# A change to a kernel

A Trainium2 kernel in raw Bass. Each change is traced through the code before it is run; then its result is given, and at the end why.

## The inputs

From the reference program:

~~~python
kernel_name = 'mk_lm_tower_d1_tok_ids256_r4_2f75c2'
~~~

The reference program's inputs, by name, type and shape:

~~~text
x: int32 [2, 1024]
L0_tok_emb_byte: float32 [64, 64]
L0_tok_hash_tables: float32 [4, 1024, 64]
L0_tok_Wq: float32 [64, 64]
L0_tok_bq: float32 [64]
L0_tok_conv_w: float32 [64, 1, 4]
L0_tok_conv_b: float32 [64]
L0_tok_Win: float32 [132, 128]
L0_tok_b_in: float32 [128]
L0_tok_Wg: float32 [128, 32]
L0_tok_bg: float32 [32]
L0_tok_Wi: float32 [128, 32]
L0_tok_bi: float32 [32]
L0_tok_Wo: float32 [32, 128]
L0_tok_bo: float32 [128]
L0_tok_ln_g: float32 [128]
L0_tok_ln_b: float32 [128]
L0_tok_mlp_w: float32 [3, 128, 128]
L0_tok_mlp_b: float32 [3, 128]
L0_tok_Wout: float32 [128, 64]
L0_tok_bout: float32 [64]
L0_attn_ln_gamma: float32 [64]
L0_attn_ln_beta: float32 [64]
L0_attn_Wq: float32 [64, 64]
L0_attn_bq: float32 [64]
L0_attn_Wk: float32 [64, 64]
L0_attn_bk: float32 [64]
L0_attn_Wv: float32 [64, 64]
L0_attn_bv: float32 [64]
L0_attn_Wpos: float32 [64, 64]
L0_attn_bpos: float32 [64]
L0_attn_Wo: float32 [64, 64]
L0_attn_bo: float32 [64]
L0_attn_u_bias: float32 [1, 4, 1, 16]
L0_attn_v_bias: float32 [1, 4, 1, 16]
L0_ffn_Wr: float32 [64, 8]
L0_ffn_br: float32 [8]
L0_ffn_W1: float32 [8, 64, 64]
L0_ffn_b1: float32 [8, 64]
L0_ffn_g1: float32 [8, 64]
L0_ffn_be1: float32 [8, 64]
L0_ffn_m1: float32 [8, 64]
L0_ffn_v1: float32 [8, 64]
L0_ffn_W2: float32 [8, 64, 64]
L0_ffn_b2: float32 [8, 64]
L0_ffn_g2: float32 [8, 64]
L0_ffn_be2: float32 [8, 64]
L0_ffn_m2: float32 [8, 64]
L0_ffn_v2: float32 [8, 64]
L0_ffn_Wo: float32 [8, 64, 64]
L0_ffn_bo: float32 [8, 64]
~~~

## The kernel

This version passes the check below. Parts that the changes do not touch are left out, as marked.

~~~python
from contextlib import ExitStack
import numpy as np
import concourse.bass as bass
from concourse import mybir
F32 = mybir.dt.float32
BF16 = mybir.dt.bfloat16
I32 = mybir.dt.int32
U32 = mybir.dt.uint32
ALU = mybir.AluOpType
ACT = mybir.ActivationFunctionType
AX = mybir.AxisListType
P = 128
B, T = 2, 1024
NT = T // P
NC = 2
CT = T // NC
TC = CT // P
V = 64
E = 64
H = 128
SS = 32
NW = 4
WINDOWS = (2, 4, 8, 16)
OFFSETS = (1, 2, 4, 8)
BASE, MOD = 257, 1024
KC = 4
SCH = 32
NQ = 4
QT = T // NQ
QG = QT // SCH
NL = 3
NH, HD = 4, 16
REL = 30
NR = 2 * REL + 1
HALF = 64
LPAD = HALF + 1
PW = 192
WIN = 192
EDGE = 32
NP6 = 96
NE, NPAIR = 8, 4
EPS_LN, EPS_BN = 1e-5, 1e-3
RING = 12
EXPERT_UNITS = tuple(b * NC + c for c in range(NC) for b in range(B))
LAG = 3
QKG = ((0, 0), (0, 1), (1, 0), (0, 2), (2, 0), (1, 1))
UNITS = B * NC
STEPS = 16
EARLY = 4
LAST = UNITS * NPAIR
NORMS = ((0, 1), (2,), (3,))
PROLOGUE = (
    ("windows", 0, 0), ("hidden", 0, 0), ("windows", 0, 1), ("hidden", 0, 1), ("tail", 0, 0), ("tail", 0, 1),
    ("tail", 0, 2), ("windows", 1, 0), ("tail", 0, 3), ("hidden", 1, 0), ("windows", 1, 1), ("tail", 0, 4), ("tail", 0, 5),
    ("tail", 0, 6), ("hidden", 1, 1), ("tail", 0, 7), ("tail", 0, 8), ("setup", 0, 0), ("setup", 0, 1), ("tail", 1, 0),
    ("setup", 0, 2), ("setup", 0, 3), ("tail", 1, 1), ("setup", 0, 4), ("tail", 1, 2), ("setup", 0, 5), ("tail", 1, 3),
    ("setup", 0, 6), ("tail", 1, 4))
SLOT = STEPS * UNITS
BESIDE = {k: (("tail", 1, 5 + k),) for k in range(4)} | {4 + k: (("setup", 1, k),) for k in range(7)} | {
    SLOT - 3: (("norm", 0, 0),), SLOT - 2: (("norm", 0, 1),), SLOT: (("norm", 0, 2),),
    SLOT + 1: (("route", 0, 1),), SLOT + 2: (("route", 0, 2),), SLOT + 3: (("route", 0, 3),),
    SLOT + 4: (("first", 0),), SLOT + 5: (("relu", 0), ("first", 1))} | {
    SLOT + 6 + 2 * g: (("relu", g + 1), ("second", g), *((("third", g - 1),) if g else ())) for g in range(EARLY)} | {
    SLOT + 7 + 2 * g: (("out", g), ("mix", g), ("first", g + 2)) for g in range(EARLY)} | {
    SLOT + 15: (("norm", 1, 0),), SLOT + 16: (("norm", 1, 1),), SLOT + 18: (("norm", 1, 2),)}
EPILOGUE = (
    ("weigh", 3, 6), ("weigh", 3, 7), ("kept", 3), ("relu", 5), ("second", 4), ("third", 3), ("combine", 0), ("out", 4),
    ("mix", 4), ("finish", 3, 0), ("finish", 3, 1), ("first", 6), ("relu", 6), ("second", 5), ("third", 4), ("out", 5),
    ("mix", 5), ("finish", 3, 2), ("finish", 3, 3), ("first", 7), ("relu", 7), ("finish", 3, 4), ("norm", 2, 0),
    ("second", 6), ("third", 5), ("out", 6), ("mix", 6), ("norm", 2, 1), ("first", 8), ("relu", 8), ("second", 7),
    ("out", 7), ("mix", 7), ("third", 6), ("first", 9), ("relu", 9), ("second", 8), ("third", 7), ("combine", 1),
    ("out", 8), ("norm", 2, 2), ("first", 10), ("relu", 10), ("second", 9), ("out", 9), ("route", 1, 1), ("first", 11),
    ("relu", 11), ("second", 10), ("out", 10), ("route", 1, 2), ("first", 12), ("relu", 12), ("second", 11), ("out", 11),
    ("route", 1, 3), *((what, g) for g in range(8, 12) for what in ("mix", "third")), ("combine", 2),
    *(step for g in range(12, LAST) for step in (
        *((("first", g + 1), ("relu", g + 1)) if g + 1 < LAST else ()), ("second", g), ("out", g), ("mix", g),
        *((("third", g - 1),) if g > 12 else ()))),
    ("third", LAST - 1), ("combine", 3))
FINISH = (4, 5, 6, 8, 9)
def order():
    steps = list(PROLOGUE)
    for t in range(STEPS * (UNITS + 1) + LAG):
        if t < STEPS * UNITS:
            steps.append(("maxima", *divmod(t, STEPS)))
        e = t - STEPS - LAG
        if e >= 0:
            steps.append(("exps", *divmod(e, STEPS)))
            u, k = divmod(e - 4, STEPS)
            if u >= 0 and k % 2 == 0:
                steps.append(("weigh", u, k // 2))
            u, k = divmod(e - STEPS, STEPS)
            if u >= 0 and k == 3:
                steps.append(("kept", u))
            if u >= 0 and k in FINISH:
                steps.append(("finish", u, FINISH.index(k)))
        u = (t + 1 - LAG) // STEPS - 1
        if t == STEPS * (u + 1) + LAG - 1 and 0 <= u < UNITS:
            steps.append(("rows", u))
        steps += BESIDE.get(t, ())
    return (*steps, *EPILOGUE)
def tower_bank(b):
    return 0 if b else 4
def max_bank(u):
    return 0 if u else 4
def f2_bank(g):
    return 2 if g < 12 or g % 2 else 6
def norm_units(i):
    return range(NC) if i < B else NORMS[i - B]
def normed(i):
    return sum(len(norm_units(k)) for k in range(i))
def constants():
    power = [1]
    for _ in range(max(WINDOWS) - 1):
        power.append(power[-1] * BASE % MOD)
    band = np.zeros((P, 2, NW, P), np.float32)
    for k, w in enumerate(WINDOWS):
        for j in range(w):
            for t in range(P):
                src = t - j
                band[src % P, 0 if src >= 0 else 1, k, t] = power[j]
    n = np.arange(NR, dtype=np.float32)[:, None]
    div = np.exp(np.arange(0, E, 2, dtype=np.float32) * np.float32(-np.log(10000.0) / E)).astype(np.float32)
    ang = n * div
    enc = np.stack([np.sin(ang), np.cos(ang)], axis=-1).reshape(NR, E).astype(np.float32)
    heads = (np.arange(E)[:, None] // HD == np.arange(NH)[None, :]).astype(np.float32)
    start = (np.arange(QT) % SCH == 0).astype(np.float32)
    pair = (np.arange(NE)[:, None, None] == 2 * np.arange(NPAIR)[None, :, None] + np.arange(P)[None, None, :] // E)
    return {
        "band": band.reshape(P, -1),
        "ident": np.eye(P, dtype=np.float32),
        "encT": np.ascontiguousarray(enc.T),
        "heads": heads,
        "start": np.broadcast_to(start, (P, QT)).copy(),
        "pair": pair.astype(np.float32).reshape(NE, NPAIR * P),
        "iota": np.arange(P, dtype=np.float32)[:, None],
    }
PACK128 = (("mlp", NL * H), ("wg", SS), ("wi", SS), ("wout", E), ("wo4", H), ("fwo", NPAIR * E), ("start", QT))
PACK64 = (("winh", H), ("aqk", 2 * E), ("av", E), ("wpos", E), ("encT", NR), ("ao", E), ("wr", NE), ("w1", NE * E),
          ("heads", NH))
COLS = (("b_in", 1), ("ln_g", 1), ("ln_b", 1), ("mlp_b", NL), ("bg", 1), ("bi", 1), ("conv_b", 1), ("gamma", 1),
        ("beta", 1), ("bqk", 1), ("u", 1), ("v", 1), ("bpos", 1), ("bo", 1), ("convw", KC // 2), ("f1", 5 * NPAIR), ("f2", 5 * NPAIR))
ROWS = (("bq", E), ("bout", E), ("bv", E), ("ao_b", E), ("br", NE))
def spans(pack):
    at, out = 0, {}
    for name, n in pack:
        out[name] = (at, at + n)
        at += n
    return out, at
S128, N128 = spans(PACK128)
S64, N64 = spans(PACK64)
SCOL, NCOL = spans(COLS)
SROW, NROW = spans(ROWS)
def tower(nc, a):
    with ExitStack() as ctx:
        def sb(name, shape, dt=F32):
            return ctx.enter_context(nc.sbuf_tensor(name, shape, dt))
        made = {}
        def sem(name):
            if name not in made:
                made[name] = ctx.enter_context(nc.semaphore(name))
            return made[name]
        ps = ctx.enter_context(nc.psum_tensor("ps", [P, 8, 512], F32))
        bank = [ps[:, i, :] for i in range(8)]
        w128, w64, cols, rows = sb("w128", [P, N128]), sb("w64", [P, N64]), sb("cols", [P, NCOL]), sb("rows", [P, NROW])
        ident, band = sb("ident", [P, P]), sb("band", [P, 2, NW, P])
        emb3 = sb("emb3", [E, V + H + E])
        iota, pair = sb("iota", [P, 1]), sb("pair", [P, NPAIR, P])
        xi, xf = sb("xi", [B * NT, P], I32), sb("xf", [B * NT, P])
        xcol = sb("xcol", [P, B, NT + 1])
        hi32 = sb("hi32", [P, NW, B * NT], I32)
        idx = sb("idx", [P, NW, B * NT], I32)
        prob = sb("prob", [P, RING, CT])
        probf = prob[:].rearrange("p r t -> p (r t)")
        emb = probf[:, 0:B * NT * NW * E].rearrange("p (n k e) -> p n k e", k=NW, e=E)
        onehot = probf[0:V + NW, B * NT * NW * E:B * NT * NW * E + B * T]
        gtab = sb("gtab", [V + NW, H])
        qtab = sb("qtab", [V, E])
        cdiag = sb("cdiag", [P, KC // 2, E])
        posb = sb("posb", [P, NH, NR])
        prod = sb("prod", [P, TC, NW, E])
        sc, sm = sb("sc", [P, TC, NW]), sb("sm", [P, TC])
        hf = sb("hf", [P, TC, E])
        hfT = sb("hfT", [P, B, KC - 1 + T])
        cf = sb("cf", [E, CT])
        hT = sb("hT", [H, B * T])
        scan = sb("scan", [P, 6, QT])
        th, ga, gd, d0, d1, cum = (scan[:, i, :] for i in range(6))
        nstart = sb("nstart", [P, QT])
        cw, aw = sb("cw", [P, QT]), sb("aw", [P, QT])
        ends = sb("ends", [P, 2, QG])
        endsf = sb("endsf", [SS, NQ, 2, QG])
        carry = sb("carry", [SS, 1 + NQ * QG])
        carryq = sb("carryq", [P, QG])
        bnc, bns = sb("bnc", [P, NC, TC, 6]), sb("bns", [P, NC, TC, 2])
        rs, rt, rv = sb("rs", [P, NT]), sb("rt", [P, NT]), sb("rv", [P, NT])
        xn = sb("xn", [P, NC, TC, H])
        act_s = sb("act_s", [H, NC, CT])
        qsc, qbi, vbi, bgh = sb("qsc", [P, 1]), sb("qbi", [P, 1]), sb("vbi", [E, 1]), sb("bgh", [P, 1])
        htok = sb("htok", [P, B * NT, E])
        prodf = prod[:].rearrange("p n k e -> p (n k e)")
        la, lb = (prodf[:, i * NT * E:(i + 1) * NT * E].rearrange("p (n e) -> p n e", e=E) for i in range(2))
        lc = sb("lc", [P, NT])
        states = band[:].rearrange("p a k t -> p (a k t)")
        lnT = sb("lnT", [P, B * T])[:]
        qk32 = act_s[:].rearrange("p c t -> p (c t)")
        hfTf = hfT[:].rearrange("p b t -> p (b t)")
        qv, wT = hfTf[:, 0:T], hfTf[:, T:2 * T]
        fin = hT[:, 0:B * NT * E].rearrange("p (n e) -> p n e", e=E)
        ctxs, ctxT = hT[:, B * NT * E:B * NT * E + CT], hT[0:E, B * NT * E + CT:B * NT * E + 2 * CT]
        part = [sb(f"part{i}", [P, T], BF16) for i in range(3)]
        qst, kst = sb("qst", [P, B, NH, T], BF16), sb("kst", [P, B, NH, T], BF16)
        vt = sb("vt", [P, B, NT, NH, 32])
        pad = probf.rearrange("p (c n h w) -> p c n h w", c=NC, n=TC, h=NH)
        bias = sb("bias", [P, B, NT, NH, WIN])
        pend = sb("pend", [P, B, NT, NH, 2])
        mx = sb("mx", [P, B, NT, NH, 3])
        junk = sb("junk", [P, 2, WIN], BF16)
        tv = sb("tv", [P, 3, TC, NH])
        tr = sb("tr", [P, 3, TC, NH])
        tp = sb("tp", [P, 3, 3, TC, NH], BF16)
        identb = sb("identb", [P, P], BF16)
        den = sb("den", [P, TC, NH])
        xnf = xn[:].rearrange("p c n h -> p (c n h)")
        ctxn = xnf[:, 0:TC * E].rearrange("p (n e) -> p n e", e=E)
        rw = xnf[:, TC * E:TC * (E + NE)].rearrange("p (n e) -> p n e", e=NE)
        rwf = rw.rearrange("p n e -> p (n e)")
        w2bd = scan[:, 0:2, :].rearrange("p a (b t) -> p (a b) t", t=P)
        fsc, fbi = sb("fsc", [P, 2, NPAIR]), sb("fbi", [P, 2, NPAIR])
        bo8 = sb("bo8", [NE, E])
        rwm = sb("rwm", [P, TC])
        ff = [bias[:, b, 0:TC].rearrange("p n h w -> p (n h w)")[:, k * CT:(k + 1) * CT] for b in range(B)
              for k in range(TC * NH * WIN // CT)]
        f1, f3 = ff[0:2], ff[6:6 + NPAIR]
        f2 = (ff[2], ff[3], act_s[:, 0, :], act_s[:, 1, :])
        wbc = ((ff[4], ff[5], ff[10], ff[11]), [sb(f"wbc1_{p}", [P, CT])[:] for p in range(NPAIR)])
        spare = bias[:, 1].rearrange("p n h w -> p (n h w)").bitcast(I32)
        xrep, xsh = spare[0:V + NW, 0:B * T], spare[0:V + NW, B * T:2 * B * T]
        def c128(name):
            return w128[:, S128[name][0]:S128[name][1]]
        def c64(name, n=E):
            return w64[0:n, S64[name][0]:S64[name][1]]
        def col(name, i=0, n=P):
            return cols[0:n, SCOL[name][0] + i:SCOL[name][0] + i + 1]
        def row(name, *mid):
            r = rows[:, SROW[name][0]:SROW[name][1]]
            for k in mid:
                r = r.rearrange("p (o n) -> p o n", o=1).to_broadcast([P, k, r.shape[-1]])
            return r
        def padding(c, at, to, of):
            rows_ = pad[:, c].rearrange("p n h w -> p (n h) w")
            return rows_[:, :, at:to], rows_[:, :, of:of + 1].to_broadcast([P, TC * NH, to - at])
# ... lines 252 to 255 left out
            def load(name, dst, src):
                sp.dma_start(dst, src).then_inc(sem(name), 16)
# ... lines 258 to 280 left out
                def stack(parts):
                    for i in parts:
                        sp.wait_ge(sem(f"part_out{i}"), 16 * (b + 1))
                        for g, pair_ in enumerate(QKG):
                            for side, st in enumerate((qst, kst)):
                                if pair_[side] == i:
                                    load(f"stacked{b}", st[HD * g:HD * g + HD, b, :, :],
                                         a["parts"][b, i, side].rearrange("h d t -> d h t"))
# ... lines 289 to 312 left out
        def _(pool):
            def after(ins, name, n):
                ins.then_inc(sem(name), 1)
                pool.wait_ge(sem(name), n)
# ... lines 317 to 328 left out
            after(nc.gpsimd.memset(kst[NP6:P, :, :, :], 1.0), "st_set", 1)
            after(nc.gpsimd.memset(vt[:, :, :, :, HD:32], 0.0), "vt_zero", 1)
            after(nc.gpsimd.memset(vt[:, :, :, :, HD:HD + 1], 1.0), "st_set", 2)
            after(nc.gpsimd.memset(mx[:], -3.0e38), "st_set", 3)
            n_corners = 0
# ... lines 334 to 345 left out
        def _(act):
            def af(out, in_, func, done, **kw):
                nc.scalar.activation(out, in_, func, **kw).then_inc(sem(done), 1)
            act.wait_ge(sem("ld_w"), 16 * 4)
            def windows(b, c):
                i = b * NC + c
                act.wait_ge(sem("sc_shift"), i + 1)
                af(sc[:].rearrange("p n k -> p (n k)"), sc[:].rearrange("p n k -> p (n k)"), ACT.Exp, "sc_exp",
                   scale=E ** -0.5)
# ... lines 355 to 392 left out
            def square(i):
                act.wait_ge(sem("centered"), i + 1)
                n = len(norm_units(i)) * TC
                af(lb[:, 0:n].rearrange("p n e -> p (n e)"), la[:, 0:n].rearrange("p n e -> p (n e)"), ACT.Square,
                   "squared")
# ... lines 398 to 428 left out
            def exps(u, j):
                if u == 0 and j == 0:
                    act.wait_ge(sem("corners"), 2 * UNITS)
                    for c in range(NC):
                        act.wait_ge(sem(f"skew_out{c}"), 16 * B)
                for e in (2 * (STEPS * u + j), 2 * (STEPS * u + j) + 1):
                    act.wait_ge(sem("pe_s"), e + 1)
                    if e >= RING:
                        act.wait_ge(sem("pe_pv"), (e - RING) // NH + 1)
                    af(prob[:, e % RING, :], bank[4 + e % 2], ACT.Exp, "exp")
            def rows(u):
                act.wait_ge(sem("pe_rows"), u + 1)
                c, b = divmod(u, B)
                for h in range(NH):
                    af(qst[NP6:NP6 + 9, b, h, c * CT:(c + 1) * CT], bank[6][32 * h:32 * h + 9, :], ACT.Copy, "rows_in")
            def kept(u):
                act.wait_ge(sem("pe_pv"), NT * (u + 1))
                if u:
                    act.wait_ge(sem("pe_ctx"), u)
                af(ctxs, bank[7], ACT.Copy, "ctxs")
            def finish(u, k):
                if k == 2:
                    act.wait_ge(sem("pe_ctxnT"), u + 1)
                    af(ctxT, bank[6][0:E, :], ACT.Copy, "ctxT")
            def norm_step(j, k):
                if k == 0:
                    square(B + j)
                elif k == 2:
                    for m, u in enumerate(NORMS[j]):
                        act.wait_ge(sem("pe_lnT"), normed(B + j) + m + 1)
                        c, b = divmod(u, B)
                        t0 = b * T + c * CT
                        af(lnT[0:E, t0:t0 + CT], bank[6 if j else m][0:E, :], ACT.Copy, "lnT")
            def route(c, k):
                if k == 1:
                    act.wait_ge(sem("rw_shift"), c + 1)
                    af(rwf, rwf, ACT.Exp, "rw_exp")
                elif k == 2:
                    act.wait_ge(sem("pe_wT"), c + 1)
                    af(wT[0:NE, c * CT:(c + 1) * CT], bank[4 * c + 3][0:NE, :], ACT.Copy, "wT")
                elif k == 3:
                    for p in range(NPAIR):
                        act.wait_ge(sem("pe_wbc"), c * NPAIR + p + 1)
                        af(wbc[c][p], bank[4 * c + p % 2], ACT.Copy, "wbc")
            def first_activation(g):
                p = g % NPAIR
                if g == 0:
                    act.wait_ge(sem("fcols"), 1)
                act.wait_ge(sem("pe_f1"), g + 1)
                if g >= 2:
                    act.wait_ge(sem("pe_f2"), g - 1)
                af(f1[g % 2], bank[g % 2], ACT.Relu, "f1", scale=fsc[:, 0, p:p + 1], bias=fbi[:, 0, p:p + 1])
            def second_activation(g):
                p = g % NPAIR
                act.wait_ge(sem("pe_f2"), g + 1)
                if g >= 4:
                    act.wait_ge(sem("f3"), g - 3)
                af(f2[g % 4], bank[f2_bank(g)], ACT.Relu, "f2", scale=fsc[:, 1, p:p + 1], bias=fbi[:, 1, p:p + 1])
            steps = {"windows": windows, "hidden": hidden, "tail": tail, "setup": setup, "exps": exps, "rows": rows,
                     "kept": kept, "finish": finish, "norm": norm_step, "route": route, "relu": first_activation,
                     "out": second_activation}
            for what, *at in order():
# ... lines 491 to 493 left out
        def _(dve):
            n_chain = [0]
            v = nc.vector
            def link(ins):
                n_chain[0] += 1
                ins.then_inc(sem("dve_chain"), 1)
                dve.wait_ge(sem("dve_chain"), n_chain[0])
            def rsqrt(x, n):
                y, t = rs[:, 0:n], rt[:, 0:n]
                link(v.tensor_scalar(t.bitcast(I32), x.bitcast(I32), 1, None, ALU.logical_shift_right))
                link(v.tensor_scalar(y.bitcast(I32), t.bitcast(I32), -1.0, float(0x5F3759DF), ALU.mult, ALU.add))
                for _ in range(3):
                    link(v.scalar_tensor_tensor(t, y, -0.5, y, ALU.mult, ALU.mult))
                    link(v.tensor_tensor(t, t, x, ALU.mult))
                    link(v.scalar_tensor_tensor(y, t, 1.5, y, ALU.add, ALU.mult))
# ... lines 509 to 648 left out
            def views(i):
                m = len(norm_units(i))
                return (m * TC, la[:, 0:m * TC].rearrange("p (b n) e -> p b n e", b=m),
                        lc[:, 0:m * TC].rearrange("p (b n) -> p b n", b=m),
                        lambda x: x[:, 0:m * TC].rearrange("p (b n o) -> p b n o", b=m, o=1).to_broadcast([P, m, TC, E]))
            def center(i, h):
                n, la4, lc2, over = views(i)
                if i:
                    dve.wait_ge(sem("pe_lnT"), normed(i))
                link(v.tensor_reduce(lc2, h, AX.X, ALU.add))
                link(v.tensor_scalar(lc[:, 0:n], lc[:, 0:n], 1.0 / E, None, ALU.mult))
                v.tensor_tensor(la4, h, over(lc), ALU.subtract).then_inc(sem("centered"), 1)
            def scale(i, twice):
                dve.wait_ge(sem("squared"), i + 1)
                dve.wait_ge(sem("centered"), i + 1)
                n, la4, _, over = views(i)
                link(v.tensor_reduce(lc[:, 0:n], lb[:, 0:n], AX.X, ALU.add))
                x = rv[:, 0:n]
                if twice:
                    link(v.tensor_scalar(x, lc[:, 0:n], (1.0 + EPS_LN) / E, EPS_LN + EPS_LN ** 2, ALU.mult, ALU.add))
                else:
                    link(v.tensor_scalar(x, lc[:, 0:n], 1.0 / E, EPS_LN, ALU.mult, ALU.add))
                rsqrt(x, n)
                v.tensor_tensor(la4, la4, over(rs), ALU.mult).then_inc(sem("ln"), 1)
            def setup(b, k):
# ... lines 674 to 678 left out
                elif k == 4:
# ... lines 680 to 689 left out
                    dve.wait_ge(sem("st_set"), 3)
                    v.tensor_tensor(vt[:, b, :, :, 0:HD], bank[tower_bank(b) + 2].rearrange("p (n h d) -> p n h d", n=NT, h=NH),
                                    rows[:, SROW["bv"][0]:SROW["bv"][1]].rearrange("p (o h d) -> p o h d", o=1, h=NH)
                                    .to_broadcast([P, NT, NH, HD]), ALU.add).then_inc(sem("vt"), 1)
                elif k == 5:
                    dve.wait_ge(sem("pe_far"), b + 1)
                    v.tensor_copy(pend[:, b].rearrange("p n h f -> p (n h f)"), bank[tower_bank(b) + 3][:, 0:NT * NH * 2]
                                  ).then_inc(sem("far"), 1)
            def region_max(u, j):
                c, b = divmod(u, B)
                if j == 0:
                    dve.wait_ge(sem(f"biased{b * NC + c}"), 16 * 2)
# ... lines 702 to 721 left out
            def max_rows(u):
                c, b = divmod(u, B)
                ns = slice(c * TC, (c + 1) * TC)
                far, m3 = pend[:, b, ns], mx[:, b, ns]
# ... lines 726 to 739 left out
            def normalize(u):
                dve.wait_ge(sem("pe_ctx"), u + 1)
                t4 = bank[6].rearrange("p (n h d) -> p n h d", n=TC, h=NH)
                link(v.reciprocal(den[:], t4[:, :, :, HD]))
                for n in range(TC):
                    v.tensor_tensor(ctxn[:, n].rearrange("p (h d) -> p h d", h=NH), t4[:, n, :, 0:HD],
                                    den[:, n].rearrange("p (h o) -> p h o", o=1).to_broadcast([P, NH, HD]),
                                    ALU.mult).then_inc(sem("ctxn"), 1)
            def residual(u):
                c, b = divmod(u, B)
                h = htok[:, (b * NC + c) * TC:(b * NC + c + 1) * TC, :]
                link(v.tensor_tensor(h, h, row("ao_b", TC), ALU.add))
                dve.wait_ge(sem("pe_ao"), u + 1)
                v.tensor_tensor(h, h, bank[6][:, 0:TC * E].rearrange("p (n e) -> p n e", n=TC), ALU.add
                                ).then_inc(sem("htok"), 1)
            def finish(u, k):
                if k == 1:
                    normalize(u)
                elif k == 4:
                    residual(u)
            def norm_step(j, k):
                if k == 0:
                    units = NORMS[j]
                    c, b = divmod(units[0], B)
                    dve.wait_ge(sem("htok"), B + units[-1] + 1)
                    h = htok[:].rearrange("p (b m) e -> p b m e", b=B)[:, b:b + len(units), c * TC:(c + 1) * TC, :]
                    center(B + j, h)
                elif k == 1:
                    scale(B + j, False)
            def route(c, k):
                if k == 1:
                    dve.wait_ge(sem("pe_r"), c + 1)
# ... lines 772 to 782 left out
            def combine(e):
                u = EXPERT_UNITS[e]
                dve.wait_ge(sem("pe_f3"), NPAIR * (e + 1))
                v.tensor_tensor(fin[:, u * TC:(u + 1) * TC, :], htok[:, u * TC:(u + 1) * TC, :],
                                bank[3][:, 0:TC * E].rearrange("p (n e) -> p n e", n=TC), ALU.add
                                ).then_inc(sem("fin"), 1)
            def mix(g):
                e, p = divmod(g, NPAIR)
                dve.wait_ge(sem("wbc"), NPAIR * (e // B) + p + 1)
                dve.wait_ge(sem("f2"), g + 1)
                if e:
                    dve.wait_ge(sem("pe_f3"), g - NPAIR + 1)
                v.tensor_tensor(f3[p], f2[g % 4], wbc[e // B][p], ALU.mult).then_inc(sem("f3"), 1)
            steps = {"windows": windows, "tail": tail, "setup": setup, "maxima": region_max, "finish": finish,
                     "norm": norm_step, "route": route, "mix": mix, "combine": combine}
            for what, *at in order():
                if what in steps:
                    steps[what](*at)
        @block.tensor
        def _(pe):
            mm = nc.tensor.matmul
            def tr_(out, in_, n=P):
                return nc.tensor.transpose(out, in_, ident[0:n, 0:n])
            pe.wait_ge(sem("ld_ident"), 16)
            pe.wait_ge(sem("xf"), 1)
            tr_(bank[0][:, 0:B * NT], xf[:], B * NT).then_inc(sem("pe_x"), 1)
            pe.wait_ge(sem("ld_band"), 16)
            pe.wait_ge(sem("xcol"), 1)
            for k in range(NW):
                o = bank[1][:, k * B * NT:(k + 1) * B * NT].rearrange("p (b n) -> p b n", b=B)
                mm(o, band[:, 0, k, :], xcol[:, :, 1:NT + 1], start=True, stop=False)
                last = mm(o, band[:, 1, k, :], xcol[:, :, 0:NT], start=False, stop=True)
            last.then_inc(sem("pe_hash"), 1)
            pe.wait_ge(sem("ld_emb"), 32)
            mm(bank[2][0:V, 0:H + E], emb3[:, 0:V], emb3[:, V:V + H + E], start=True, stop=True)
            pe.wait_ge(sem("ld_w"), 16 * 4)
            mm(bank[2][0:E, 256:256 + NR], c64("wpos"), c64("encT"), start=True, stop=True).then_inc(sem("pe_tab"), 1)
            pe.wait_ge(sem("tab"), 18)
            pe.wait_ge(sem("onehot"), 2)
            def windows(b, c):
                i = b * NC + c
                for q in ((0, 1) if i == 0 else (i + 1,) if i + 1 < B * NC else ()):
                    if q >= 2:
                        pe.wait_ge(sem("sc_shift"), q - 1)
                    for n in range(TC):
                        t0 = (q * TC + n) * P
                        last = mm(bank[q % 2 * 2][:, n * E:(n + 1) * E], onehot[0:V, t0:t0 + P], qtab[:], start=True, stop=True)
                    last.then_inc(sem("pe_q"), 1)
            def hidden(b, c):
                i = b * NC + c
                if i:
                    pe.wait_ge(sem("h0"), i)
                mm(bank[3], gtab[:], onehot[:, i * CT:(i + 1) * CT], start=True, stop=False)
                pe.wait_ge(sem("hf"), i + 1)
                for n in range(TC):
                    for half in range(2):
                        last = mm(bank[1][E * half:E * half + E, n * P:(n + 1) * P], hf[:, n, :], ident[:],
                                  start=True, stop=True)
                last.then_inc(sem("pe_hfT"), 1)
                pe.wait_ge(sem("hfT"), 2 * (i + 1))
                for j in range(KC // 2):
                    last = mm(bank[1][0:E, :], cdiag[:, j, :], hfT[:, b, c * CT + 2 * j:c * CT + 2 * j + CT],
                              start=(j == 0), stop=(j == KC // 2 - 1))
                last.then_inc(sem("pe_conv"), 1)
                pe.wait_ge(sem("cf"), i + 1)
                mm(bank[3], c64("winh"), cf[:], start=False, stop=True).then_inc(sem("pe_h0"), 1)
            def tail(b, k):
                if k == 0:
                    pe.wait_ge(sem("h0"), NC * (b + 1))
                    if b:
                        pe.wait_ge(sem("sc_shift"), NC * B)
                    for o, w in ((0, "wg"), (QT, "wi")):
                        for q in range(NQ):
                            last = mm(bank[tower_bank(b)][SS * q:SS * q + SS, o:o + QT], c128(w),
                                      hT[:, b * T + q * QT:b * T + (q + 1) * QT], start=True, stop=True)
                    last.then_inc(sem("pe_gd"), 1)
                elif k == 1:
                    pe.wait_ge(sem("ends"), b + 1)
                    for q in range(NQ):
                        last = mm(bank[tower_bank(b) + 2][0:SS, q * 2 * QG:(q + 1) * 2 * QG], ident[:, SS * q:SS * q + SS],
                                  ends[:].rearrange("p a g -> p (a g)"), start=True, stop=True)
                    last.then_inc(sem("pe_ends"), 1)
                elif k == 2:
                    pe.wait_ge(sem("carry"), b + 1)
                    for q in range(NQ):
                        last = mm(bank[tower_bank(b) + 2][SS * q:SS * q + SS, 128:128 + QG], ident[0:SS, 0:SS],
                                  carry[:, q * QG:(q + 1) * QG], start=True, stop=True)
                    last.then_inc(sem("pe_carry"), 1)
                elif k == 3:
                    pe.wait_ge(sem("h_bo"), b + 1)
                    pe.wait_ge(sem("states"), NQ * (b + 1))
                    for c in range(NC):
                        for n in range(TC):
                            t0 = c * CT + n * P
                            o = bank[tower_bank(b) + 2 + c][:, n * H:(n + 1) * H]
                            mm(o, hT[:, b * T + t0:b * T + t0 + P], ident[:], start=True, stop=False)
                            last = mm(o, states[:, t0:t0 + P], c128("wo4"), start=False, stop=True)
                        last.then_inc(sem("pe_y"), 1)
                elif k == 4:
                    for c in range(NC):
                        i = b * NC + c
                        pe.wait_ge(sem("xn"), TC * (i + 1))
                        for n in range(TC):
                            last = tr_(bank[tower_bank(b) + c][:, n * P:(n + 1) * P], xn[:, c, n, :])
                        last.then_inc(sem("pe_xnT"), 1)
                elif k < 5 + NL:
                    l = k - 5
                    for c in range(NC):
                        i = b * NC + c
                        if l:
                            pe.wait_ge(sem("mlp_add"), (b * NL + l - 1) * NC + c + 1)
                        else:
                            pe.wait_ge(sem("hn"), i + 1)
                        mm(bank[tower_bank(b) + 2 - 2 * (l % 2) + c], c128("mlp")[:, l * H:(l + 1) * H], hT[:, i * CT:(i + 1) * CT],
                           start=True, stop=True).then_inc(sem("pe_mlp"), 1)
                else:
                    pe.wait_ge(sem("mlp_add"), NL * NC * (b + 1))
                    for n in range(NT):
                        last = mm(bank[tower_bank(b)][:, n * E:(n + 1) * E], hT[:, b * T + n * P:b * T + (n + 1) * P], c128("wout"),
                                  start=True, stop=True)
                    last.then_inc(sem("pe_out"), 1)
            def ln_transposes(i, first):
                pe.wait_ge(sem("ln"), i + 1)
                for m in range(len(norm_units(i))):
                    for n in range(TC):
                        last = tr_(bank[first + m][0:E, n * P:(n + 1) * P], la[:, m * TC + n, :])
                    last.then_inc(sem("pe_lnT"), 1)
            def setup(b, k):
                if k == 2:
                    ln_transposes(b, tower_bank(b) + 2)
                elif k == 3:
                    pe.wait_ge(sem("lnT_zero"), 1)
                    for c in range(NC):
                        i = b * NC + c
                        pe.wait_ge(sem("lnT"), i + 1)
                        mm(bank[tower_bank(b) + c], c64("aqk", P), lnT[:, i * CT:(i + 1) * CT], start=True, stop=True
                           ).then_inc(sem("pe_qk"), 1)
                elif k == 4:
                    for n in range(NT):
                        last = mm(bank[tower_bank(b) + 2][:, n * E:(n + 1) * E], lnT[:, b * T + n * P:b * T + (n + 1) * P],
                                  c64("av", P), start=True, stop=True)
                    last.then_inc(sem("pe_v"), 1)
                elif k >= 5:
                    c = k - 5
                    if not c:
                        pe.wait_ge(sem("qv"), NC * (b + 1))
                        for n in range(NT):
                            last = mm(bank[tower_bank(b) + 3][:, n * 2 * NH:(n + 1) * 2 * NH], qv[:, n * P:(n + 1) * P],
                                      posb[:, :, 0::NR - 1], start=True, stop=True)
                        last.then_inc(sem("pe_far"), 1)
                    for n in range(c * TC, (c + 1) * TC):
                        if n >= 2:
                            pe.wait_ge(sem("padmid"), b * NT + n - 1)
                        mm(bank[tower_bank(b) + n % 2][:, 0:NH * NR], qv[:, n * P:(n + 1) * P],
                           posb[:].rearrange("e h r -> e (h r)"), start=True, stop=True).then_inc(sem("pe_pos"), 1)
            def max_scores(u, j):
                c, b = divmod(u, B)
                h, n = j % NH, c * TC + j // NH
                i = STEPS * u + j
                if c == 0 and j == 0:
                    pe.wait_ge(sem(f"stacked{b}"), 16 * 12)
                    pe.wait_ge(sem("st_set"), 3)
                if u <= 1 and j == 0:
                    pe.wait_ge(sem("vt"), u + 1)
                    pe.wait_ge(sem("far"), u + 1)
                    pe.wait_ge(sem("padmid"), NT * (u + 1))
                if i >= 2:
                    pe.wait_ge(sem("mx"), i - 1)
                for a_ in range(2):
                    last = mm(bank[max_bank(u) + 2 * (i % 2) + a_], qst[0:NP6, b, h, n * P:(n + 1) * P],
                              kst[0:NP6, b, h, a_ * 512:(a_ + 1) * 512], start=True, stop=True)
                last.then_inc(sem("pe_m"), 1)
            def key_scores(u, i):
                c, b = divmod(u, B)
                k, h = divmod(i, NH)
                e = u * NT * NH + i
                if i < NH:
                    pe.wait_ge(sem("rows_in"), NH * u + i + 1)
                if i == 0:
                    pe.wait_ge(sem(f"biased{b * NC + c}"), 16 * 2)
                    pe.wait_ge(sem("corners"), 2 * (b * NC + c + 1))
                if e >= 2:
                    pe.wait_ge(sem("exp"), e - 1)
                o = bank[4 + e % 2]
                t0 = c * CT
                left, right = min(max(k * P, t0), t0 + CT), min(max((k + 1) * P, t0), t0 + CT)
                def product(rows_, s0, s1, q0, q1, at, stop):
                    return mm(o[at:at + s1 - s0, q0 - t0:q1 - t0], kst[0:rows_, b, h, s0:s1], qst[0:rows_, b, h, q0:q1],
                              start=True, stop=stop)
                def position(j0, j1, n, at, q0=0, q1=P):
                    return mm(o[at:at + j1 - j0, n * P + q0 - t0:n * P + q1 - t0], bias[:, b, n, h, j0:j1],
                              ident[:, q0:q1], start=False, stop=True)
                if left > t0:
                    last = product(NP6 + 9, k * P, (k + 1) * P, t0, left, 0, True)
                if right < t0 + CT:
                    last = product(NP6 + 6, k * P, (k + 1) * P, right, t0 + CT, 0, True)
                before, after = t0 <= (k - 1) * P < t0 + CT, t0 <= (k + 1) * P < t0 + CT
                if left < right:
                    product(NP6 + 3, k * P, (k + 1) * P, left, right, 0, False)
                    last = position(EDGE, EDGE + P, k, 0)
                if before:
                    product(NP6 + 3, k * P, k * P + EDGE, k * P - EDGE, k * P, 0, False)
                if after:
                    product(NP6 + 3, (k + 1) * P - EDGE, (k + 1) * P, (k + 1) * P, (k + 1) * P + EDGE, P - EDGE, False)
                if before:
                    last = position(EDGE + P, WIN, k - 1, 0, P - EDGE, P)
                if after:
                    last = position(0, EDGE, k + 1, P - EDGE, 0, EDGE)
                last.then_inc(sem("pe_s"), 1)
            def weigh(u, k):
                b = u % B
                pe.wait_ge(sem("exp"), (u * NT + k + 1) * NH)
                if u and k == 0:
                    pe.wait_ge(sem("ctxs"), u)
                for h in range(NH):
                    last = mm(bank[7][32 * h:32 * h + 32, :], vt[:, b, k, h, :], prob[:, ((u * NT + k) * NH + h) % RING, :],
                              start=(k == 0), stop=(k == NT - 1))
                last.then_inc(sem("pe_pv"), 1)
            def exps(u, j):
                key_scores(u, 2 * j)
                key_scores(u, 2 * j + 1)
            def rows(u):
                if u >= 2:
                    pe.wait_ge(sem("htok"), B + u - 1)
                pe.wait_ge(sem("tp"), u + 1)
                for h in range(NH):
                    for n in range(TC):
                        last = mm(bank[6][32 * h:32 * h + 9, n * P:(n + 1) * P],
                                  tp[:, :, :, n, h].rearrange("p a q -> p (a q)"), identb[:], start=True, stop=True)
                last.then_inc(sem("pe_rows"), 1)
            def finish(u, k):
                if k == 0:
                    pe.wait_ge(sem("ctxs"), u + 1)
                    pe.wait_ge(sem("rows_in"), NH * min(u + 2, UNITS))
                    pe.wait_ge(sem("htok"), B + u)
                    if u == UNITS - 1:
                        pe.wait_ge(sem("lnT"), normed(B + 2))
                    for n in range(TC):
                        last = tr_(bank[6][:, n * P:(n + 1) * P], ctxs[:, n * P:(n + 1) * P])
                    last.then_inc(sem("pe_ctx"), 1)
                elif k == 2:
                    pe.wait_ge(sem("ctxn"), TC * (u + 1))
                    for n in range(TC):
                        last = tr_(bank[6][0:E, n * P:(n + 1) * P], ctxn[:, n, :])
                    last.then_inc(sem("pe_ctxnT"), 1)
                elif k == 3:
                    pe.wait_ge(sem("ctxT"), u + 1)
                    for n in range(TC):
                        last = mm(bank[6][:, n * E:(n + 1) * E], ctxT[:, n * P:(n + 1) * P], c64("ao"),
                                  start=True, stop=True)
                    last.then_inc(sem("pe_ao"), 1)
            def norm_step(j, k):
                if k == 2:
                    if j == 0:
                        pe.wait_ge(sem("mx"), UNITS * STEPS)
                    ln_transposes(B + j, 6 if j else 0)
            def route(c, k):
                if k == 1:
                    pe.wait_ge(sem("lnT"), normed(B + 1 + 2 * c))
                    if c:
                        pe.wait_ge(sem("exp"), UNITS * NT * NH)
                    for n in range(TC):
                        o, t0 = bank[4 * c + 2][:, n * NE:(n + 1) * NE], c * CT + n * P
                        mm(o, lnT[:, t0:t0 + P], c64("wr", P), start=True, stop=False)
                        last = mm(o, lnT[:, T + t0:T + t0 + P], c64("wr", P), start=False, stop=True)
                    last.then_inc(sem("pe_r"), 1)
                elif k == 2:
                    pe.wait_ge(sem("rw"), c + 1)
                    for n in range(TC):
                        last = tr_(bank[4 * c + 3][0:NE, n * P:(n + 1) * P], rw[:, n, :])
                    last.then_inc(sem("pe_wT"), 1)
                elif k == 3:
                    pe.wait_ge(sem("wT"), c + 1)
                    pe.wait_ge(sem("ld_f"), 16 * 4)
                    for p in range(NPAIR):
                        if p >= 2:
                            pe.wait_ge(sem("wbc"), NPAIR * c + p - 1)
                        mm(bank[4 * c + p % 2], pair[:, p, :], wT[:, c * CT:(c + 1) * CT], start=True, stop=True
                           ).then_inc(sem("pe_wbc"), 1)
            def first_layer(g):
                u, p = EXPERT_UNITS[g // NPAIR], g % NPAIR
                if g >= B * NPAIR and not p:
                    pe.wait_ge(sem("lnT"), normed(B + g // NPAIR))
                if g == 0:
                    pe.wait_ge(sem("wbc"), NPAIR)
                if g >= 2:
                    pe.wait_ge(sem("f1"), g - 1)
                mm(bank[g % 2], c64("w1", P)[:, p * P:(p + 1) * P], lnT[:, u * CT:(u + 1) * CT],
                   start=True, stop=True).then_inc(sem("pe_f1"), 1)
            def third_layer(g):
                e, p = divmod(g, NPAIR)
                t0 = EXPERT_UNITS[e] % NC * CT
                pe.wait_ge(sem("f3"), g + 1)
                if e and not p:
                    pe.wait_ge(sem("fin"), e)
                for n in range(TC):
                    o = bank[3][:, n * E:(n + 1) * E]
                    if not p:
                        mm(o, wT[0:NE, t0 + n * P:t0 + (n + 1) * P], bo8[:], start=(n == 0), stop=False)
                    last = mm(o, f3[p][:, n * P:(n + 1) * P], c128("fwo")[:, p * E:(p + 1) * E],
                              start=False, stop=(p == NPAIR - 1 and n == TC - 1))
                last.then_inc(sem("pe_f3"), 1)
            def second_layer(g):
                e, p = divmod(g, NPAIR)
                pe.wait_ge(sem("f1"), g + 1)
                if g:
                    pe.wait_ge(sem("f2"), g)
                mm(bank[f2_bank(g)], w2bd[:, p, :], f1[g % 2], start=True, stop=True).then_inc(sem("pe_f2"), 1)
            steps = {"windows": windows, "hidden": hidden, "tail": tail, "setup": setup, "maxima": max_scores,
                     "exps": exps, "rows": rows, "weigh": weigh, "finish": finish, "norm": norm_step, "route": route,
                     "first": first_layer, "second": second_layer, "third": third_layer}
            for what, *at in order():
                if what in steps:
                    steps[what](*at)
def skewed(skew, b, ns, g):
    flat = skew[b, ns].rearrange("n h p c -> (n h) (p c)")
    at = HALF * g * PW + LPAD - 2
    return flat[:, at:at + HALF * (PW - 1)].rearrange("m (i c) -> i m c", c=PW - 1)[:, :, 0:2 * HALF]
def layout(inputs):
    w = {k: np.asarray(v) for k, v in inputs.items()}
    t = lambda n: w["L0_tok_" + n]
    a = lambda n: w["L0_attn_" + n]
    f = lambda n: w["L0_ffn_" + n]
    k = constants()
    tall = lambda x, n=P: np.concatenate([x, np.zeros((n - x.shape[0], x.shape[1]), np.float32)])
    pairs = lambda x: x.reshape(NPAIR, 2 * E).T
    v1 = lambda x: x.reshape(-1, 1)
    w128 = {
        "mlp": t("mlp_w").transpose(1, 0, 2).reshape(H, NL * H), "wg": t("Wg"), "wi": t("Wi"), "wout": t("Wout"),
        "wo4": np.tile(t("Wo"), (NQ, 1)),
        "fwo": f("Wo").reshape(NPAIR, 2 * E, E).transpose(1, 0, 2).reshape(P, NPAIR * E), "start": k["start"],
    }
    w64 = {
        "winh": t("Win")[E:2 * E], "aqk": np.concatenate([a("Wq").T, a("Wk").T], 1), "av": a("Wv").T,
        "wpos": a("Wpos").T, "encT": k["encT"], "ao": a("Wo").T, "wr": f("Wr"),
        "w1": f("W1").transpose(1, 0, 2).reshape(E, NE * E), "heads": k["heads"],
    }
    cols = {
        "b_in": v1(t("b_in")), "ln_g": v1(t("ln_g")), "ln_b": v1(t("ln_b")), "mlp_b": t("mlp_b").T,
        "bg": np.tile(v1(t("bg")), (NQ, 1)), "bi": np.tile(v1(t("bi")), (NQ, 1)), "conv_b": tall(v1(t("conv_b"))),
        "gamma": tall(v1(a("ln_gamma"))), "beta": tall(v1(a("ln_beta"))),
        "bqk": np.concatenate([v1(a("bq")), v1(a("bk"))]), "u": tall(v1(a("u_bias"))), "v": tall(v1(a("v_bias"))),
        "bpos": tall(v1(a("bpos"))), "bo": v1(t("bo")),
        "convw": t("conv_w")[:, 0, :].reshape(E, KC // 2, 2).transpose(2, 0, 1).reshape(P, KC // 2),
        "f1": np.concatenate([pairs(f(n)) for n in ("b1", "g1", "be1", "m1", "v1")], 1),
        "f2": np.concatenate([pairs(f(n)) for n in ("b2", "g2", "be2", "m2", "v2")], 1),
    }
    rows = {"bq": t("bq"), "bout": t("bout"), "bv": a("bv"), "ao_b": a("bo"), "br": f("br")}
    side = lambda pack, d: np.concatenate([d[n] for n, _ in pack], 1)
    return {
        "x": w["x"], "ident": k["ident"], "band": k["band"], "iota": k["iota"], "pair": tall(k["pair"]),
        "emb3": np.concatenate([t("emb_byte").T, t("Win")[0:E], t("Wq")], 1), "winm": t("Win")[2 * E:],
        "w128": side(PACK128, w128), "w64": tall(side(PACK64, w64)), "cols": side(COLS, cols),
        "rows": np.concatenate([rows[n] for n, _ in ROWS])[None, :], "bo8": f("bo"),
        "w2": f("W2").reshape(NPAIR, 2, E, E).transpose(1, 2, 0, 3), "table": t("hash_tables").reshape(NW * MOD, E),
    }
def kernel(**inputs):
    import concourse.bacc as bacc
    from concourse.bass_utils import run_bass_kernel_spmd
    nc = bacc.Bacc("TRN2", target_bir_lowering=False, num_devices=1)
    arrays = {k: np.ascontiguousarray(v) for k, v in layout(inputs).items()}
    tensors = {k: nc.dram_tensor("in_" + k, v.shape, mybir.dt.from_np(v.dtype), kind="ExternalInput").ap()
               for k, v in arrays.items()}
    tensors["out"] = nc.dram_tensor("result", (B, T, E), F32, kind="ExternalOutput").ap()
    tensors["skew"] = nc.dram_tensor("skewed", (B, NT, NH, P, PW), F32).ap()
    tensors["parts"] = nc.dram_tensor("query_key_parts", (B, 3, 2, NH, HD, T), BF16).ap()
    tower(nc, tensors)
    return run_bass_kernel_spmd(nc, [{"in_" + k: v for k, v in arrays.items()}], core_ids=[0]).results[0]["result"]
~~~

## The check

Each version is built for the chip and then run in the instruction-level simulator with its race detector on. The run must end, and the outputs must be finite and agree with the reference within bounds. A version can fail by a data race, a semaphore race, a deadlock, NaN or inf, wrong values, a read of memory that it has not written, or a refusal by the build. The simulator fills memory that was never written with NaN and refuses most reads of bytes that still belong to an earlier tile. The race detector takes semaphore waits and drains, with what follows from them, as order. Queue order serves between TensorE's matmuls and transposes, except in the row-tile case below; on another engine it does not order a compute instruction's write after an earlier compute instruction's read, whatever the distance. It also counts as data races, when nothing orders them, two engines on one PSUM bank and 32-partition quadrant, reads included; two matmuls from different row tiles of one tiling mode into one bank and quadrant; and two Pool instructions in which different Q7 cores both read or both write the same 16 partitions, the cores being counted from each operand's start partition. A wait on an engine's compute instruction covers its earlier compute instructions. Most reads of SBUF or PSUM bytes last written under another tensor's name are refused, padding included.

## Change 1, to the kernel above

~~~diff
--- before.py
+++ after.py
@@ -58,11 +58,12 @@
 SLOT = STEPS * UNITS
 BESIDE = {k: (("tail", 1, 5 + k),) for k in range(4)} | {4 + k: (("setup", 1, k),) for k in range(7)} | {
     SLOT - 3: (("norm", 0, 0),), SLOT - 2: (("norm", 0, 1),), SLOT: (("norm", 0, 2),),
-    SLOT + 1: (("route", 0, 1),), SLOT + 2: (("route", 0, 2),), SLOT + 3: (("route", 0, 3),),
-    SLOT + 4: (("first", 0),), SLOT + 5: (("relu", 0), ("first", 1))} | {
-    SLOT + 6 + 2 * g: (("relu", g + 1), ("second", g), *((("third", g - 1),) if g else ())) for g in range(EARLY)} | {
-    SLOT + 7 + 2 * g: (("out", g), ("mix", g), ("first", g + 2)) for g in range(EARLY)} | {
-    SLOT + 15: (("norm", 1, 0),), SLOT + 16: (("norm", 1, 1),), SLOT + 18: (("norm", 1, 2),)}
+    SLOT + 2: (("route", 0, 1),), SLOT + 4: (("route", 0, 2),), SLOT + 5: (("route", 0, 3),),
+    SLOT + 6: (("first", 0),), SLOT + 7: (("relu", 0), ("first", 1))} | {
+    SLOT + 8 + 2 * g: (("relu", g + 1), ("second", g), *((("third", g - 1),) if g else ())) for g in range(EARLY)} | {
+    SLOT + 9 + 2 * g: (("out", g), ("mix", g), ("first", g + 2), *((("norm", 1, 0),) if g == EARLY - 1 else ()))
+    for g in range(EARLY)} | {SLOT + 16: (("norm", 1, 1),), SLOT + 18: (("norm", 1, 2),)}
+KEYS = ((0, 5, 1, 6, 2, 7, 3, 4), (4, 0, 5, 1, 6, 2, 7, 3))
 EPILOGUE = (
     ("weigh", 3, 6), ("weigh", 3, 7), ("kept", 3), ("relu", 5), ("second", 4), ("third", 3), ("combine", 0), ("out", 4),
     ("mix", 4), ("finish", 3, 0), ("finish", 3, 1), ("first", 6), ("relu", 6), ("second", 5), ("third", 4), ("out", 5),
@@ -954,7 +955,7 @@
                 last.then_inc(sem("pe_m"), 1)
             def key_scores(u, i):
                 c, b = divmod(u, B)
-                k, h = divmod(i, NH)
+                k, h = KEYS[c][i // NH], i % NH
                 e = u * NT * NH + i
                 if i < NH:
                     pe.wait_ge(sem("rows_in"), NH * u + i + 1)
@@ -995,7 +996,7 @@
                 if u and k == 0:
                     pe.wait_ge(sem("ctxs"), u)
                 for h in range(NH):
-                    last = mm(bank[7][32 * h:32 * h + 32, :], vt[:, b, k, h, :], prob[:, ((u * NT + k) * NH + h) % RING, :],
+                    last = mm(bank[7][32 * h:32 * h + 32, :], vt[:, b, KEYS[u // B][k], h, :], prob[:, ((u * NT + k) * NH + h) % RING, :],
                               start=(k == 0), stop=(k == NT - 1))
                 last.then_inc(sem("pe_pv"), 1)
             def exps(u, j):
~~~

### Trace

1. The diff, hunk by hunk.
   - `BESIDE`: route(0,1..3) moves from SLOT+1,2,3 to SLOT+2,4,5. first(0) moves to +6, relu(0)/first(1) to +7, the even expert steps to +8+2g and the odd ones to +9+2g. norm(1,0) is folded into the g=3 entry. It touches banks 0-3 and 6, and f1, f2, f3, wbc, wT, rw, la.
   - `KEYS`: a new table with two rows of eight key blocks.
   - `key_scores`: `k, h = KEYS[c][i // NH], i % NH`. It touches banks 4 and 5, kst, qst, bias.
   - `weigh`: vt is indexed by `KEYS[u // B][k]`. The prob slot, `start`, `stop` and the waits keep the position k.

2. Does the dict union drop an entry? SLOT is 64. The keys are 61, 62, 64; 66, 68, 69, 70, 71; even 72, 74, 76, 78; odd 73, 75, 77, 79; then 80 and 82. The early keys are 0-10. None repeats. Is 82 reached? `range(STEPS * (UNITS + 1) + LAG)` is range(83), so it is the last trip. The g=3 entry is at 79 with out(3), mix(3), first(5), norm(1,0). The epilogue opens its expert part with relu(5), second(4), third(3), which joins on without a gap or repeat.

3. Does any moved step wait on a later one? Each engine follows the same global order.
   - t=64: norm(0,2) copies give lnT=6. t=66: route(0,1) waits `normed(3)` = 2+2+2 = 6.
   - The softmax part of DVE's route is left out, so its internal waits cannot be quoted. The 1, 2, 3 order of the route steps is unchanged.
   - t=69: route(0,3) leaves wbc at 4. t=70: first(0) waits 4. t=71: relu(0), first(1).
   - t=72: relu(1) needs pe_f1=2 from t=71; second(0) needs f1=1.
   - t=73: out(0) needs pe_f2=1; mix(0) needs f2=1; first(2) needs f1=1.
   - t=74: third(0) needs f3=1 from t=73; second(1) needs f2=1.
   - t=78: second(3) needs f1=4, and relu(4) has pe_f1=5 from first(4) at t=77. t=79: first(5) needs f1=4.
   Every wait has its source earlier in the order.

4. How does the chain interleave with finish(2)? u=2 is finished at t=67+k, that is 71, 72, 73, 75, 76. At t=73 ACT does ctxT before out(0). ctxT waits pe_ctxnT=3, from PE finish(2,2), which needs ctxn from DVE at t=72. DVE reaches that before mix(0). At t=76 residual(2) makes htok=5, and DVE's norm(1,0) at t=79 waits B+2+1=5. rows(3) at t=66 now stands before route(0,1) on PE. It waits htok=4, from residual(1) at t=19+32+9=60, and tp=4. The tp increment is in the omitted max_rows, but DVE has no "rows" entry and its last maxima step is at t=63, before t=66. No printed dependency makes a cycle.

5. Do the PSUM banks of the moved steps meet another engine? maxima for u≥1 uses banks 0-3 and ends at t=63; norm(0,2) waits mx=64 before it writes banks 0 and 1. route(0) writes bank 2, bank 3, then banks 0 and 1. first(0) waits wbc=4, so ACT has finished reading banks 0 and 1. second(0) writes bank 2 after DVE's logits led to rw, which PE waited for. third(0) writes bank 3 after wT was copied, since PE waited `wT`. Exps stay in banks 4 and 5, weigh in 7. Bank 6 at t=82: PE waits ln=4, which DVE sends after residual(2) has read the bank. That closes the banks.

6. Do the SBUF aliases still hold? f1, f3, wbc[0] and f2[0..1] lie in `bias[:, b, 0:TC]`. Blocks 0-3 are read by `position` only for c=0, in units 0 and 1, whose last exps are at t=19+31=50. In c=1, key block 3 has `after` true and reads bias n=4, which is outside ff. ACT's first write there follows pe_wbc, and the Trainium skill states that matmuls complete in program order, so the t=50 reads are done. norm(1,2) writes lnT columns 512-1023; first(0..5) reads units 0 and 2, columns 0-511 and 1024-1535. For la, center waits pe_lnT=6. rw and ctxn occupy disjoint parts of xn.

7. Is each KEYS row a permutation? (0,5,1,6,2,7,3,4) has 0-7 once each, and so has (4,0,5,1,6,2,7,3). Both sites select the row by u//B, since c = u//B. Position 1 at u=0 scores block 5 into e=4..7 and prob slots 4-7; weigh(0,1) reads slots `(0*8+1)*4+h` = 4-7 with vt block 5. Position 7 at u=3, e=124..127, has block 3: slots 124%12=4 to 7, and weigh reads the same slots with vt block 3.

8. Do the waits keyed on i still cover the data? `i < NH` waits rows_in NH*u+i+1, and h=i for the first four products whatever the block, so head h's rows 96-104 are in. Later blocks reuse those heads. `stacked`, `biased`, `corners` and `vt` cover whole batches or units, not one block. The ring guard `(e - RING) // NH + 1` counts positions, as pe_pv does.

9. Do the reordered blocks leave columns unwritten or clear accumulating bits?
   - c=0, block 5: left=right=512, one product covers 0-511; before is 512<512, false.
   - c=0, block 4: the same full product, then before (384): product into rows 0-31, columns 480-511, and its position.
   - c=1, block 4: left=512, right=640; columns 640-1023 then the diagonal with position, then the after edge into rows 96-127.
   - c=1, block 0: full product, NP6+6 rows, no edges.
   - Inner blocks: the skill page on PSUM says a first_mm clears the bank over the written quadrants. The diagonal position comes before the edge products, and the two edges use quadrants 0 and 3, so neither pending group is cleared.
   Each block is self-contained in its bank, so the order of blocks does not matter. In bank 7, `start=(k == 0)` and `stop=(k == NT - 1)` still follow position; head h owns quadrant h. The start is the first write and the rest add.

10. Are values kept? The max shift and the row constants in qst do not depend on key order, and the denominator column of vt is summed with the same permutation. Only fp32 summation order changes.

11. The forecast is a pass. The riskiest new access is vt paired with a prob slot under the permuted order; `vt[:, b, KEYS[u // B][k], h, :]` with the same row as `KEYS[c][i // NH]` closes it. The remaining doubt is the omitted route and max_rows code on DVE.

Verdict before the run: it passes the check (chance of passing: 93 in 100).

### Result

The version passed the check.

## Why change 1 passed

A near version deadlocked:

~~~text
DeadlockException: Deadlock detected!
simulate(): machine quiescent with 41 timeline(s) still parked — deadlock:
  core 0 I-144: parked on SemWait { wait: SyncWait { sync_type: semaphore, id: 124, ant_name: Some("fin"), wait_mode: sem_ge_imm, wait_value: Some(1), wait_reg: None }, receive_overhead_ns: 0 }
  core 0 I-2106: parked on SemWait { wait: SyncWait { sync_type: semaphore, id: 155, ant_name: Some("squared"), wait_mode: sem_ge_imm, wait_value: Some(4), wait_reg: None }, receive_overhead_ns: 11 }
[cut]
~~~

From that version to this one:

~~~diff
--- before.py
+++ after.py
@@ -62,6 +62,6 @@
     SLOT + 6: (("first", 0),), SLOT + 7: (("relu", 0), ("first", 1))} | {
     SLOT + 8 + 2 * g: (("relu", g + 1), ("second", g), *((("third", g - 1),) if g else ())) for g in range(EARLY)} | {
-    SLOT + 9 + 2 * g: (("out", g), ("mix", g), ("first", g + 2), *(("norm", 1, k) for k in range(2) if g + k == 3))
-    for g in range(EARLY)} | {SLOT + 18: (("norm", 1, 2),)}
+    SLOT + 9 + 2 * g: (("out", g), ("mix", g), ("first", g + 2), *((("norm", 1, 0),) if g == EARLY - 1 else ()))
+    for g in range(EARLY)} | {SLOT + 16: (("norm", 1, 1),), SLOT + 18: (("norm", 1, 2),)}
 KEYS = ((0, 5, 1, 6, 2, 7, 3, 4), (4, 0, 5, 1, 6, 2, 7, 3))
 EPILOGUE = (
~~~

The easiest break was the LayerNorm hand-off folded into the expert pipeline. DVE's `center(3)`, called by norm(1,0), increments `centered`. ACT's `square(3)`, under the same step, waits `centered` at 4 and increments `squared`. DVE's `scale(3)`, under norm(1,1), waits `sem("squared"), i + 1`, which is 4.

Here `*((("norm", 1, 0),) if g == EARLY - 1 else ())` puts norm(1,0) at t=79. `SLOT + 16: (("norm", 1, 1),)` puts norm(1,1) at t=80, and norm(1,2) follows at 82. DVE has therefore issued the subtraction before it waits for the square.

In the near version `for k in range(2) if g + k == 3` matched k=1 at g=2 first. norm(1,1) fell at t=77, ahead of norm(1,0) at t=79. DVE parked on `squared` ≥ 4, while the `centered` increment that ACT needs stood behind that wait in DVE's own stream.

The message shows `squared` with wait value 4. Its `fin` ≥ 1 is likely a consequence: `combine(0)` comes later on DVE, in `EPILOGUE`. The message names neither engine. The deciding rule is in the code: a wait cannot stand before the only work on the same engine that leads to its increment.

The `KEYS` hunks hold because both sites select the same row, each a permutation.

On a chip. No chip run of this version is shown, and a pass in the simulator leaves that open.

The trace in hindsight. The forecast was right. Step 2 lists the deciding keys, 79, 80 and 82, and the last trip at 82. Steps 3 and 4 clear the expert and finish(2) waits, and steps 7 to 9 clear the `KEYS` pairing.

The place the near version broke is covered only by general sentences, step 3's "Every wait has its source earlier in the order" and step 4's "No printed dependency makes a cycle". No step traces `centered` = 4, then `squared` = 4, then `scale(3)`. Step 5 takes ln=4 from DVE as given.

Steps 3 and 4 relied in part on the left-out DVE route and max_rows lines, and step 11 names them as the remaining doubt. The passing run settles that doubt for the checker, along with the order of rows(3) before route(0,1).

To carry over. When steps of one chain are rescheduled in an order shared by all engines, expand the table entries into slot numbers, then check for each engine that a wait comes after that engine's own work leading to the awaited increment, here `centered` before `squared` before `ln`.
